# Layout of the split left-operand slots, the router's operand views, and the slot-release wait in the Scalar engine's fill routine

A Trainium2 kernel in raw Bass, reviewed for correctness before it was run.

## The reference

~~~python
import numpy as np
import jax
import jax.numpy as jnp
def _softmax(x, axis=-1):
    return jax.nn.softmax(x, axis=axis)
def _gelu(x):
    return jax.nn.gelu(x, approximate=True)
def _silu(x):
    return jax.nn.silu(x)
def _sigmoid(x):
    return jax.nn.sigmoid(x)
def _layernorm(x, axis=-1, eps=1e-05):
    m = jnp.mean(x, axis=axis, keepdims=True)
    v = jnp.var(x, axis=axis, keepdims=True)
    return (x - m) / jnp.sqrt(v + eps)
def _scatter_add(tgt, idx, src, axis=0):
    return tgt.at[idx].add(src)
def _segment_sum(src, seg, n):
    return jax.ops.segment_sum(src, seg, n)
kernel_name = 'mk_flamingo_gated_d1_seqx_r4_1fc376'
def setup_inputs(seed: int=0):
    np.random.seed(seed)
    _w = jnp.asarray
    def _rec_inputs():
        import jax
        import jax.numpy as jnp
        _rk = jax.random.key(seed)
        x = -0.0002928 + 1 * jax.random.normal(jax.random.fold_in(_rk, 1), (16, 128, 1024), jnp.float32)
        _lenS = 128 - jax.random.randint(jax.random.fold_in(_rk, 7), (16,), 0, max(1, 128 // 4) + 1, jnp.int32)
        _lenS2 = 128 - jax.random.randint(jax.random.fold_in(_rk, 8), (16,), 0, max(1, 128 // 4) + 1, jnp.int32)
        _ctx_4096P = jax.random.normal(jax.random.fold_in(_rk, 11), (16, 16, 1024), jnp.float32)
        _ctx_4096c = jax.random.dirichlet(jax.random.fold_in(_rk, 511), 0.3 * jnp.ones((16,), jnp.float32), (16, 128))
        _ctx_4096t = jnp.einsum('bsk,bkd->bsd', _ctx_4096c, _ctx_4096P)
        _ctx_4096t = _ctx_4096t * jax.lax.rsqrt(jnp.mean(jnp.square(_ctx_4096t)) + 1e-12) * 0.953939
        ctx_4096 = -2.8382e-05 + 0.999851 * (_ctx_4096t + 0.3 * jax.random.normal(jax.random.fold_in(_rk, 611), (16, 128, 1024), jnp.float32))
        _validS = jnp.arange(128)[None, :] < _lenS[:, None]
        _validS2 = jnp.arange(128)[None, :] < _lenS2[:, None]
        _causal = jnp.tril(jnp.ones((128, 128), dtype=bool))
        mask_1x1xSxS2_ff0 = jnp.where(jnp.ones((1, 1, 128, 128), dtype=bool), 0.0, -1000000000.0).astype(jnp.float32)
        _g = jax.random.normal(jax.random.fold_in(_rk, 9001), (2, 1), jnp.float32)
        _g = jnp.sign(_g) * jnp.maximum(jnp.abs(_g), 1.0) + (_g == 0) * 1.0
        g_xattn = _g[0]
        g_ffn = _g[1]
        return (x, ctx_4096, mask_1x1xSxS2_ff0, g_xattn, g_ffn)
    x, ctx_4096, mask_1x1xSxS2_ff0, g_xattn, g_ffn = _rec_inputs()
    def _L0_xattn_setup():
        import jax, jax.numpy as jnp
        import numpy as np
        NUM_HEADS = 32
        NUM_KV_HEADS = 8
        HEAD_DIM = 128
        HIDDEN = 1024
        EPS = 1e-05
        def rmsnorm(x, w, eps=EPS):
            xf = x.astype(jnp.float32)
            var = jnp.mean(xf * xf, axis=-1, keepdims=True)
            return w * (xf * jax.lax.rsqrt(var + eps)).astype(x.dtype)
        key = jax.random.key(seed)
        ks = jax.random.split(key, 10)
        B, Q, KV = (1, 256, 1601)
        s = 1.0 / np.sqrt(HIDDEN)
        return {'hidden_states': jax.random.normal(ks[0], (B, Q, HIDDEN), jnp.float32), 'cross_attention_states': jax.random.normal(ks[1], (B, KV, HIDDEN), jnp.float32), 'attention_mask': jnp.zeros((B, 1, Q, KV), jnp.float32), 'q_proj_w': jax.random.normal(ks[2], (NUM_HEADS * HEAD_DIM, HIDDEN), jnp.float32) * s, 'k_proj_w': jax.random.normal(ks[3], (NUM_KV_HEADS * HEAD_DIM, HIDDEN), jnp.float32) * s, 'v_proj_w': jax.random.normal(ks[4], (NUM_KV_HEADS * HEAD_DIM, HIDDEN), jnp.float32) * s, 'o_proj_w': jax.random.normal(ks[5], (HIDDEN, NUM_HEADS * HEAD_DIM), jnp.float32) * s, 'q_norm_w': jnp.ones((HEAD_DIM,), jnp.float32), 'k_norm_w': jnp.ones((HEAD_DIM,), jnp.float32)}
    _L0_xattn_all = _L0_xattn_setup()
    _L0_xattn_in = {k: v for k, v in _L0_xattn_all.items() if k in ('q_proj_w', 'k_proj_w', 'v_proj_w', 'o_proj_w', 'q_norm_w', 'k_norm_w')}
    del _L0_xattn_all
    def _L0_ffn_setup():
        import jax, jax.numpy as jnp
        import numpy as np
        BATCH, SEQ, D = (2, 512, 1024)
        K, TOPK, RANK = (64, 16, 16)
        ALPHA = 32.0
        SCALING = ALPHA / RANK
        key = jax.random.key(seed)
        k1, k2, k3, k4 = jax.random.split(key, 4)
        x = jax.random.normal(k1, (BATCH, SEQ, D), dtype=jnp.float32)
        A = jax.random.normal(k2, (K, RANK, D), dtype=jnp.float32) * 0.02
        B = jax.random.normal(k3, (K, D, RANK), dtype=jnp.float32) * 0.02
        Wr = jax.random.normal(k4, (K, D), dtype=jnp.float32) * 0.02
        return {'x': x, 'A': A, 'B': B, 'Wr': Wr}
    _L0_ffn_all = _L0_ffn_setup()
    _L0_ffn_in = {k: v for k, v in _L0_ffn_all.items() if k in ('A', 'B', 'Wr')}
    del _L0_ffn_all
    return {'x': x, 'ctx_4096': ctx_4096, 'mask_1x1xSxS2_ff0': mask_1x1xSxS2_ff0, 'g_xattn': g_xattn, 'g_ffn': g_ffn, 'L0_xattn_q_proj_w': _L0_xattn_in['q_proj_w'], 'L0_xattn_k_proj_w': _L0_xattn_in['k_proj_w'], 'L0_xattn_v_proj_w': _L0_xattn_in['v_proj_w'], 'L0_xattn_o_proj_w': _L0_xattn_in['o_proj_w'], 'L0_xattn_q_norm_w': _L0_xattn_in['q_norm_w'], 'L0_xattn_k_norm_w': _L0_xattn_in['k_norm_w'], 'L0_ffn_A': _L0_ffn_in['A'], 'L0_ffn_B': _L0_ffn_in['B'], 'L0_ffn_Wr': _L0_ffn_in['Wr']}
def reference(x, ctx_4096, mask_1x1xSxS2_ff0, g_xattn, g_ffn, L0_xattn_q_proj_w, L0_xattn_k_proj_w, L0_xattn_v_proj_w, L0_xattn_o_proj_w, L0_xattn_q_norm_w, L0_xattn_k_norm_w, L0_ffn_A, L0_ffn_B, L0_ffn_Wr):
    import jax
    import jax.numpy as jnp
    def _L0_xattn_ref(hidden_states, cross_attention_states, attention_mask, q_proj_w, k_proj_w, v_proj_w, o_proj_w, q_norm_w, k_norm_w):
        import jax, jax.numpy as jnp
        import numpy as np
        NUM_HEADS = 32
        NUM_KV_HEADS = 8
        HEAD_DIM = 128
        HIDDEN = 1024
        EPS = 1e-05
        def rmsnorm(x, w, eps=EPS):
            xf = x.astype(jnp.float32)
            var = jnp.mean(xf * xf, axis=-1, keepdims=True)
            return w * (xf * jax.lax.rsqrt(var + eps)).astype(x.dtype)
        B, Q, _ = hidden_states.shape
        KV = cross_attention_states.shape[1]
        n_rep = NUM_HEADS // NUM_KV_HEADS
        q = (hidden_states @ q_proj_w.T).reshape(B, Q, NUM_HEADS, HEAD_DIM).transpose(0, 2, 1, 3)
        k = (cross_attention_states @ k_proj_w.T).reshape(B, KV, NUM_KV_HEADS, HEAD_DIM).transpose(0, 2, 1, 3)
        v = (cross_attention_states @ v_proj_w.T).reshape(B, KV, NUM_KV_HEADS, HEAD_DIM).transpose(0, 2, 1, 3)
        q = rmsnorm(q, q_norm_w)
        k = jnp.repeat(k, n_rep, axis=1)
        v = jnp.repeat(v, n_rep, axis=1)
        k = rmsnorm(k, k_norm_w)
        scale = 1.0 / np.sqrt(HEAD_DIM)
        scores = jnp.einsum('bhqd,bhkd->bhqk', q, k) * scale + attention_mask
        attn = jax.nn.softmax(scores.astype(jnp.float32), axis=-1).astype(q.dtype)
        out = jnp.einsum('bhqk,bhkd->bhqd', attn, v)
        out = out.transpose(0, 2, 1, 3).reshape(B, Q, NUM_HEADS * HEAD_DIM)
        return out @ o_proj_w.T
    def _L0_ffn_ref(x, A, B, Wr):
        import jax, jax.numpy as jnp
        import numpy as np
        BATCH, SEQ, D = (2, 512, 1024)
        K, TOPK, RANK = (64, 16, 16)
        ALPHA = 32.0
        SCALING = ALPHA / RANK
        prefix = x.shape[:-1]
        xf = x.reshape(-1, x.shape[-1])
        N = xf.shape[0]
        scores = xf @ Wr.T
        top_vals, top_idx = jax.lax.top_k(scores, TOPK)
        gates = jax.nn.softmax(top_vals, axis=-1)
        G = jnp.zeros((N, K), xf.dtype).at[jnp.arange(N)[:, None], top_idx].set(gates)
        h = jnp.einsum('nd,krd->nkr', xf, A)
        out = jnp.einsum('nkr,kdr->nd', h * G[:, :, None], B)
        return (out * SCALING).reshape(*prefix, -1)
    x = x + jnp.tanh(g_xattn[0]) * _L0_xattn_ref(_layernorm(x, axis=-1), ctx_4096, mask_1x1xSxS2_ff0, L0_xattn_q_proj_w, L0_xattn_k_proj_w, L0_xattn_v_proj_w, L0_xattn_o_proj_w, L0_xattn_q_norm_w, L0_xattn_k_norm_w)
    x = x + jnp.tanh(g_ffn[0]) * _L0_ffn_ref(_layernorm(x, axis=-1), L0_ffn_A, L0_ffn_B, L0_ffn_Wr)
    return x
_drawn_inputs = setup_inputs
def setup_inputs(seed=0):
    import zlib
    import numpy as np
    out = dict(_drawn_inputs(seed))
    spreads = {'L0_xattn_q_norm_w': (1.0, 0.2), 'L0_xattn_k_norm_w': (1.0, 0.2)}
    factors = {'L0_ffn_Wr': 2.851}
    for name, (base, spread) in spreads.items():
        noise = np.random.default_rng([zlib.crc32(name.encode()), seed]).standard_normal(out[name].shape)
        drawn = base * np.exp(spread * noise) if base else spread * noise
        out[name] = jnp.asarray(drawn.astype(out[name].dtype))
    for name, factor in factors.items():
        out[name] = (out[name] * factor).astype(out[name].dtype)
    return out
~~~

## The kernel before

This version deadlocked:

~~~text
DeadlockException: Deadlock detected!
simulate(): machine quiescent with 18 timeline(s) still parked — deadlock:
  core 0 I-13550: parked on SemWait { wait: SyncWait { sync_type: semaphore, id: 115, ant_name: Some("t_lo_done"), wait_mode: sem_ge_imm, wait_value: Some(60), wait_reg: None }, receive_overhead_ns: 12 }
  core 0 I-1471: parked on SemWait { wait: SyncWait { sync_type: semaphore, id: 122, ant_name: Some("s_lo_done"), wait_mode: sem_ge_imm, wait_value: Some(567), wait_reg: None }, receive_overhead_ns: 0 }
  core 0 I-20323: parked on SemWait { wait: SyncWait { sync_type: semaphore, id: 198, ant_name: Some("rt_done"), wait_mode: sem_ge_imm, wait_value: Some(1), wait_reg: None }, receive_overhead_ns: 4 }
  core 0 I-25909: parked on SemWait { wait: SyncWait { sync_type: semaphore, id: 114, ant_name: Some("t_hi_done"), wait_mode: sem_ge_imm, wait_value: Some(60), wait_reg: None }, receive_overhead_ns: 7 }
  core 0 I-25912: parked on DeviceAcquire { device: Engine { engine: DVE, component: WAIT_STAGE }, role: OTHER, parts: DeviceParts { mask: 65535, mode: 0 } }
  core 0 I-30182: parked on SemWait { wait: SyncWait { sync_type: semaphore, id: 188, ant_name: Some("f_seeded"), wait_mode: sem_ge_imm, wait_value: Some(15), wait_reg: None }, receive_overhead_ns: 35 }
  core 0 I-30183: parked on DeviceAcquire { device: Engine { engine: Pool, component: WAIT_STAGE }, role: OTHER, parts: DeviceParts { mask: 65535, mode: 0 } }
[cut]
~~~

Parts that the change does not touch are left out, as marked.

~~~python
import concourse.bass as bass
from concourse import mybir
from contextlib import ExitStack
FP32 = mybir.dt.float32
FP32R = mybir.dt.float32r
ALU = mybir.AluOpType
ACT = mybir.ActivationFunctionType
AX = mybir.AxisListType
P = 128
S = 128
BATCHES = 16
HIDDEN = 1024
HALF = 512
HEADS, KV_HEADS, HEAD_DIM = 32, 8, 128
EXPERTS, RANK, TOPK = 64, 16, 16
EPS = 1e-5
LOWEST = -3.0e38
PAIRS = 8
SEVEN = (0, 1, 2, 3, 4, 5, 6)
BANK_OF = (0, 1, 2, 3, 0, 2, 3)
KV0, QA0, DRAIN0, O0, A0, B0, ENTRIES = 0, 16, 48, 50, 82, 90, 98
class Entry:
    def __init__(self, e):
        self.e, self.ks = e, SEVEN
        if e < QA0:
            self.tau = e // 8
            if e == 0:
                self.ks = (0, 4, 2, 3, 1, 5, 6)
        elif e < DRAIN0:
            self.tau = 2 + (e - QA0) // 16
        elif e < O0:
            self.tau, self.ks = None, ()
        elif e < A0:
            self.tau = 4 + (e - O0) // 8
        elif e < B0:
            self.tau = 8
        else:
            self.tau = 9
TAUS = 10
TOKEN_SETS = (2, 3)
FILL_POSITIONS = (4, 5, 6, 7, 9, 10, 11)
FILL_POSITIONS_QUERY = (2, 4, 5, 6, 7, 8, 9)
class Plan:
    def __init__(self):
# ... lines 45 to 51 left out
        for entry in self.entries:
            e = entry.e
            self.beat0.append(beat)
            beat += len(entry.ks) or 7
            if entry.ks:
                self.order[e] = loads
                loads += 1
# ... lines 59 to 61 left out
                self.last_of_set[entry.tau] = e
            self.sums.append(sums)
            for k in self.a_order(e):
                fills += 1
                self.fill[e, k] = fills
                self.slot_free[e, k] = last_user.get(k, 0)
            for k in entry.ks:
                products += 1
                self.prod[e, k] = products
# ... lines 71 to 74 left out
                last_user[k] = products
        self.t_order = {t: SEVEN for t in range(TAUS)}
        self.t_order[0] = (0, 4, 2, 3, 1, 5, 6)
        self.t_due = {}
        for t in range(1, TAUS):
            start = self.beat0[self.last_of_set[t - 1]]
            for k, at in zip(self.t_order[t], FILL_POSITIONS_QUERY if t in (3, 4) else FILL_POSITIONS):
                self.t_due.setdefault(start + at, []).append((t, k))
    def a_order(self, e):
        entry = self.entries[e]
        if e == 0:
            return (0, 4, 6, 2, 1, 3, 5)
        return SEVEN if entry.ks else ()
    def t_fill(self, t, k):
        return 7 * t + self.t_order[t].index(k) + 1
    def next(self, e):
        e += 1
        while e < ENTRIES and not self.entries[e].ks:
            e += 1
        return e if e < ENTRIES else None
    def beats(self, e):
        return range(self.beat0[e], self.beat0[e] + (len(self.entries[e].ks) or 7))
def lay_out(i):
    import numpy as np
    def stationary(rows):
        w = rows.reshape(-1, 2, P, 2, 4, P).transpose(0, 5, 1, 3, 4, 2)
        w = w.reshape(-1, P, 2, 2, HALF)
        return np.stack([w[:, :, 0, 0], w[:, :, 1, 0], w[:, :, 1, 1], w[:, :, 0, 1]], axis=2)
    def moving(w):
        t = w.reshape(2, HALF, 2, 4, P).transpose(2, 0, 4, 3, 1).reshape(2, 2, P, 4 * HALF)
        return np.stack([t[0, 0], t[1, 0], t[0, 1], t[1, 1]])
    def pairs(rows):
        return rows.reshape(2, 2, 4, *rows.shape[1:]).swapaxes(1, 2).reshape(PAIRS, 2, *rows.shape[1:])
    wk, wv, wo = i["L0_xattn_k_proj_w"], i["L0_xattn_v_proj_w"], i["L0_xattn_o_proj_w"]
    w_b = i["L0_ffn_B"].transpose(1, 0, 2).reshape(HIDDEN, EXPERTS * RANK)
    sets = [np.concatenate([wk[HALF * s:HALF * s + HALF], wv[HALF * s:HALF * s + HALF]]) for s in range(2)]
    sets += [wo[:, HIDDEN * c:HIDDEN * c + HIDDEN] for c in range(4)] + [i["L0_ffn_A"].reshape(HIDDEN, HIDDEN), w_b]
    wr = i["L0_ffn_Wr"].reshape(EXPERTS, 2, 4, P).transpose(3, 1, 2, 0)
# ... lines 113 to 124 left out
class Declared:
    def __init__(self, nc, arrays):
        def arg(name):
            return nc.dram_tensor(f"in_{name}", arrays[name].shape, FP32, kind="ExternalInput").ap()
        def scratch(name, *shape):
            return nc.dram_tensor(name, shape, FP32).ap()
        self.x, self.ctx, self.w_q, self.w_r = (arg(k) for k in ("x", "ctx", "w_q", "w_r"))
        self.sets = arg("sets")
        self.mask, self.norm_w, self.gates, self.ident, self.eps = (arg(k) for k in ("mask", "norm_w", "gates", "ident", "eps"))
        self.combos = scratch("combos", 8, 4, P, 4 * HALF)
        self.keys = scratch("keys", 2, 2, 8, P, 4, S)
        self.values = scratch("values", 2, 2, 8, P, 4, S)
        self.xt = scratch("xt", 2, 7, 4, P, HALF)
        self.x2t = scratch("x2t", PAIRS, P, 4, HALF)
        self.heads = scratch("heads", PAIRS, 4, P, 4, 4, S)
        self.sums = scratch("sums", PAIRS, P, 4, HALF)
        self.x2 = scratch("x2", BATCHES, S, HIDDEN)
        self.gated = scratch("gated", PAIRS, P, 4, HALF)
        self.y = nc.dram_tensor("out_y", (BATCHES, S, HIDDEN), FP32, kind="ExternalOutput").ap()
class Sbuf:
    def __init__(self, nc):
        self.nc, self.at = nc, -(-nc.sbuf_base // 64) * 64
    def over(self, name, shape, at, dtype=FP32):
        return self.nc.alloc_sbuf_tensor_at(name, shape, dtype, offset=at)
    def put(self, name, shape, dtype=FP32):
        size = 4
        for n in shape[1:]:
            size *= n
        step = 64 if size >= 64 else 32
        self.at = -(-self.at // step) * step
        t = self.over(name, shape, self.at, dtype)
        self.at += -(-size // 32) * 32
        return t
    def pair(self, name, shape):
        hi = self.put(name + "_hi", shape, FP32R)
        lo = self.put(name + "_lo", shape, FP32R)
        size = 4
        for n in shape[1:]:
            size *= n
        return hi, lo, self.over(name + "_raw", shape, self.at - size)
def build(nc, d):
    with ExitStack() as ctx:
        program(nc, d, Plan(), [ctx.enter_context(nc.psum_tensor(f"bank{i}", [P, 512], FP32)) for i in range(8)],
                lambda name: ctx.enter_context(nc.semaphore(name)), ctx)
def program(nc, d, plan, bank, sem, ctx):
    m = Sbuf(nc)
    t_hi, t_lo, t_raw, s_hi, s_lo = [], [], [], [], []
    for k in SEVEN:
        hi, lo, raw = m.pair(f"t{k}", [P, 4, HALF])
        t_hi.append(hi), t_lo.append(lo), t_raw.append(raw)
    s_at = m.at = -(-m.at // 64) * 64
    for k in SEVEN:
        s_hi.append(m.put(f"s{k}_hi", [P, HALF], FP32R))
        s_lo.append(m.put(f"s{k}_lo", [P, HALF], FP32R))
    s_all = m.over("s_all", [P, 7, 2, HALF], s_at, FP32R)
    staged = m.put("staged", [P, 7, HALF])
    ev, usum = m.put("ev", [P, HALF]), m.put("usum", [P, HALF])
    ident, mask = m.put("ident", [P, P]), m.put("mask", [P, S])
    small, used = m.put("small", [P, 200]), [0]
    def columns_of(n):
        used[0] += n
        return small[:, used[0] - n:used[0]]
    nw, gates_in, eps = columns_of(2), columns_of(2), columns_of(1)
    kw, tgx, tgf, tg2 = (columns_of(1) for _ in range(4))
    k_ss, k_ln, k_seed, k_v, k_t, k_rstd = ([columns_of(4) for w in range(2)] for _ in range(6))
    q_ss, q_ln, q_seed, q_v, q_t, q_rstd = ([columns_of(4) for w in range(2)] for _ in range(6))
    nmax, rsum, rinv = ([columns_of(4) for w in range(2)] for _ in range(3))
    x_stats = [columns_of(12).rearrange("p (i s) -> p i s", i=2) for w in range(2)]
    x_mv = [columns_of(2) for w in range(2)]
    x_ln, x_seed, x_v, x_t, x_rstd = ([columns_of(1) for w in range(2)] for _ in range(5))
    g_nmax, g_sum, g_inv = (columns_of(2) for _ in range(3))
    assert used[0] <= 200
    region = m.at = -(-m.at // 64) * 64
    m.at = region
    vt = [m.put(f"v_rows{w}", [P, 4, S]) for w in range(2)]
    pc_at = m.at
    m.put("b21_room", [P, 4, HALF])
    xr = [m.put(f"x_rows{w}", [P, HIDDEN]) for w in range(2)]
    kr = [m.put(f"k_rows{w}", [P, 4, S]) for w in range(2)]
    kn = [m.put(f"k_normed{w}", [P, 4, S]) for w in range(2)]
    kt = [m.put(f"k_columns{w}", [P, 4, S]) for w in range(2)]
    xo_at = m.at
    xo = m.put("x_columns", [P, 7, 4, S])
    b11_again, b21_again = m.over("b11_again", [P, 4, HALF], xo_at), m.over("b21_again", [P, 4, HALF], pc_at)
    end = m.at
    m.at = region
    kg = [m.put(f"keys{w}", [P, 4, S]) for w in range(2)]
    qt = [m.put(f"queries{w}", [P, 4, S]) for w in range(4)]
    v_hi, v_lo, v_raw = [], [], []
    for w in range(2):
        hi, lo, raw = m.pair(f"values{w}", [P, 4, S])
        v_hi.append(hi), v_lo.append(lo), v_raw.append(raw)
    pr = [m.put(f"probs{w}", [P, 4, S]) for w in range(3)]
    ot = [m.put(f"heads{w}", [P, 2, 2, S]) for w in range(2)]
    pt_hi, pt_lo = m.put("probs_t_hi", [P, 4, 4, S], FP32R), m.put("probs_t_lo", [P, 4, 4, S], FP32R)
    end = max(end, m.at)
    m.at = region
    acc_at = m.at
    acc = [m.put(f"sums{w}", [P, 4, HALF]) for w in range(2)]
    xr2_at = m.at
    xr2 = [m.put(f"x2_rows{w}", [P, HIDDEN]) for w in range(2)]
    xo2_at = m.at
    xo2 = m.put("x2_columns", [P, 4, HALF])
    rw_at = m.at
    rw_hi, rw_lo, rw_raw = m.pair("router", [P, 2, 4, P])
    sct = m.put("router_scores_t", [P, 2 * S])
    sc, ex = m.put("router_scores", [P, 2, EXPERTS]), m.put("router_exps", [P, 2, EXPERTS])
    w2, w1 = m.put("without16", [P, 2, EXPERTS]), [m.put(f"gates_of_tokens{w}", [P, 2, EXPERTS]) for w in range(2)]
    top8, next8 = m.put("top8", [P, 2, 8]), m.put("next8", [P, 2, 8])
    end = max(end, m.at)
    ring = [m.over(f"ranks{w}", [P, HALF], acc_at + (w + 4) % 8 * HALF * 4) for w in range(8)]
    gc = m.over("gated_columns", [P, 4, HALF], xr2_at)
    yr = [[m.over("y_rows00", [P, HIDDEN], xo2_at), m.over("y_rows01", [P, HIDDEN], xo2_at + HIDDEN * 4)],
          [m.over("y_rows10", [P, HIDDEN], acc_at + 2 * HIDDEN * 4), m.over("y_rows11", [P, HIDDEN], acc_at + 3 * HIDDEN * 4)]]
    ct = [m.over(name, [P, HALF], rw_at + w * HALF * 4) for w, name in enumerate(("c22", "c12", "c21"))]
    assert end <= nc.sbuf_top, (end, nc.sbuf_top)
    const_in, gate_tanh, gate_set, kw_set = sem("const_in"), sem("gate_tanh"), sem("gate_set"), sem("kw_set")
    t_in = [sem(f"t_in{k}") for k in SEVEN]
    again_in, b12_in = [sem(f"again_in{w}") for w in range(2)], sem("b12_in")
    t_hi_done, t_lo_done, t0_combo, t0_combo_pool = sem("t_hi_done"), sem("t_lo_done"), sem("t0_combo"), sem("t0_combo_pool")
# ... lines 245 to 273 left out
    CONSTS = 5
    GATE_STEPS = 10
# ... lines 276 to 283 left out
    def tiles_at(beat, table):
        found = []
        for i in range(PAIRS):
            at = beat - plan.beat0[A0 + i + 1]
            found += [(i, t) for t in table.get(at, ())]
        return found
    GATED_AT = {2: (0, 1), 4: (2,), 5: (3,)}
    COLUMNS_AT = {4: (0, 1), 6: (2,), 7: (3,)}
    COPIED_AT = {5: (0, 1), 7: (2,), 8: (3,)}
    OUT_AT = {9: (0,)}
# ... lines 294 to 315 left out
    RESULT = ((1, 1), (0, 0), (0, 1), (1, 0))
    @block.sync
    def _(sp):
        def refill(e, k):
# ... lines 320 to 328 left out
            else:
# ... lines 330 to 334 left out
                else:
                    src = d.combos[which, {1: 0, 6: 1, 2: 2, 3: 3}[k]].rearrange("p (k c) -> p k c", k=4)
            sp.dma_start(t_raw[k][:, :, :], src).then_inc(t_in[k], 16)
        def stage(e, before):
            if before is not None:
# ... lines 340 to 342 left out
            elif e < DRAIN0:
                src = d.w_q[(e - QA0) % 16]
            elif e < A0:
                c, i = (e - O0) // 8, pair_of(e - O0)
                pieces = 4 * (16 * (i // 4) + 4 * c + 4)
                for w in range(2):
                    sp.wait_ge(ot_out[w], 16 * (pieces // 2))
                src = d.heads[i, c].rearrange("p b h q -> p b (h q)")
            elif e < B0:
                i = e - A0
                sp.wait_ge(ft_out, 16 * (i + 1))
                src = d.x2t[pair_of_output(i)]
            else:
                i = e - B0
                sp.wait_ge(h_out, 16 * (i + 1))
                src = d.gated[pair_of_output(i)]
# ... lines 359 to 418 left out
        def sums_in(q):
# ... lines 420 to 427 left out
            for w in range(2):
                half = acc[b][:, 2 * w:2 * w + 2, :]
                if q < 8:
                    sp.dma_start(half.rearrange("p c q -> p (c q)"), d.x[tiles(pair_of(q))[w]]).then_inc(acc_in[b], 16)
                else:
                    sp.dma_start(half, d.sums[pair_of(q), :, 2 * w:2 * w + 2, :]).then_inc(acc_in[b], 16)
        def finish(beat):
            for f, at in finishing(beat):
# ... lines 436 to 467 left out
        def y_rows_out(i, w):
            sp.wait_ge(y_set, 3 * i + 2 + w)
            if w == 0:
                sp.wait_ge(taken[0], plan.after[B0 + i, 4])
            sp.dma_start(d.y[tiles(pair_of_output(i))[w]], yr[i % 2][w][:, :]).then_inc(y_out[i % 2], 16)
        b_in = [d.sets[0, b].rearrange("p (k c) -> p k c", k=4) for b in range(4)]
        stage(0, None)
        sp.dma_start(t_raw[0][:, :, :], b_in[0]).then_inc(t_in[0], 16)
        sp.dma_start(t_raw[4][:, :, :], b_in[1]).then_inc(t_in[4], 16)
        sp.dma_start(t_raw[1][:, :, :], b_in[2]).then_inc(b12_in, 16)
        sp.dma_start(b11_again[:, :, :], b_in[0]).then_inc(again_in[0], 16)
        sp.dma_start(t_raw[5][:, :, :], b_in[3]).then_inc(t_in[5], 16)
        sp.dma_start(b21_again[:, :, :], b_in[1]).then_inc(again_in[1], 16)
        sp.dma_start(nw[:, :], d.norm_w).then_inc(const_in, 16)
# ... lines 482 to 487 left out
        for e in range(KV0, QA0):
            for j in SEVEN:
                refill(e, entries[e].ks[j])
                if j == 1:
                    stage(e + 1, e)
# ... lines 493 to 530 left out
        for q in range(32):
            e = O0 + q
            for j in SEVEN:
                refill(e, j)
                if j == 0 and q == 0:
# ... lines 536 to 545 left out
                finish(plan.beat0[e] + j)
        for e in range(A0, B0):
            for j in SEVEN:
                refill(e, j)
                if j == 1:
                    stage(e + 1, e)
                finish(plan.beat0[e] + j)
                gated_out(plan.beat0[e] + j)
                if e == B0 - 1 and j == 4:
                    rows2_in(0)
        for i in range(PAIRS):
            e = B0 + i
            for j in SEVEN:
                gated_out(plan.beat0[e] + j)
                if j == 1 and i < PAIRS - 1:
# ... lines 561 to 571 left out
    def _(pe):
        def part(e, k, at):
# ... lines 574 to 580 left out
            w = k
            cols = slice(at * P, at * P + P)
            start = k < 4 and at == 0
            out, high, low = out[:, :], t_hi[k][:, at, :], t_lo[k][:, at, :]
            if entry.tau in TOKEN_SETS:
                out = out.rearrange("p (a c) -> p a c", a=4)
                high = t_hi[k][:, :, at * P:at * P + P]
                low = t_lo[k][:, :, at * P:at * P + P]
            nc.tensor.matmul(out, s_hi[w][:, cols], high, start=start, stop=False, skip_group_check=True)
            nc.tensor.matmul(out, s_hi[w][:, cols], low, start=False, stop=False, skip_group_check=True)
            done = nc.tensor.matmul(out, s_lo[w][:, cols], high, start=False, stop=at == 3, skip_group_check=True)
            if at == 3:
                done.then_inc(prod, 1)
# ... lines 594 to 596 left out
        def key_columns(e, w):
# ... lines 598 to 603 left out
            done.then_inc(kt_done, 1)
        def x_columns(t, half):
            u = t // 2
            if half == 0:
                pe.wait_ge(x_norm, t + 1)
                if t % 2:
# ... lines 610 to 616 left out
            for i in range(4):
                at = (4 * half + i) * P
                done = nc.tensor.transpose(bank[6 + half][:, i * P:i * P + P], xr[t % 2][:, at:at + P], ident[:, :])
            done.then_inc(xt_done, 1)
        def query_rows(i):
# ... lines 622 to 651 left out
            blk, pair = 1 - r // 2, (w // 2) % 2
            pe.wait_ge(pt_lo_done, 4 * q + 2 * (r // 2) + 2)
            pe.wait_ge(v_lo_done, 2 * (q // 2) + (1 if blk else 2))
            if w:
                pe.wait_ge(ot_copied, w)
            else:
                pe.wait_ge(xo_act, 24)
            for i in range(2):
                a, out = 2 * (r % 2) + i, bank[7][:, i * 256:i * 256 + 256].rearrange("p (h q) -> p h q", h=2)
                heads = slice(2 * pair, 2 * pair + 2)
                nc.tensor.matmul(out, v_hi[blk][:, a, :], pt_hi[:, heads, a, :], start=True, stop=False)
                nc.tensor.matmul(out, v_hi[blk][:, a, :], pt_lo[:, heads, a, :], start=False, stop=False)
                done = nc.tensor.matmul(out, v_lo[blk][:, a, :], pt_hi[:, heads, a, :], start=False, stop=True)
            done.then_inc(pv_done, 1)
        def row_columns(i, w):
            pe.wait_ge(f_norm, 2 * i + w + 1)
            if i == PAIRS - 1 and w:
                pe.wait_ge(rt_copied, 1)
                pe.wait_ge(gate_step, 1)
            for half in range(2):
                b, rows = 4 + 2 * w + half, xr2[w]
                if i:
                    pe.wait_ge(fo_act, 4 * i - 3 + 2 * w + half)
                for c in range(4):
                    at = (4 * half + c) * P
                    done = nc.tensor.transpose(bank[b][:, c * P:c * P + P], rows[:, at:at + P], ident[:, :])
                done.then_inc(ft_done, 1)
        def finish(beat):
            for i, at in finishing(beat):
                if at == 5:
                    row_columns(i, 0)
                if at == 7:
                    row_columns(i, 1)
        def router(i):
            out = bank[score_banks(i)[0]][:, 0:2 * S].rearrange("p (b q) -> p b q", b=2)
            pe.wait_ge(s_lo_done, plan.fill[A0 + i, 6])
            if i == 0:
                pe.wait_ge(rw_lo_done, 1)
            if i < 2:
                pe.wait_ge(fo_act, 27 + 2 * i)
            else:
                pe.wait_ge(rt_copied, i)
            for half in range(2):
                for at in range(4):
                    cols = slice(at * P, at * P + P)
                    high, low = (s_all[:, 4 * half:4 * half + 3:2, b, cols] for b in range(2))
                    nc.tensor.matmul(out, rw_hi[:, half, at, :], high, start=half == 0 and at == 0, stop=False)
                    nc.tensor.matmul(out, rw_hi[:, half, at, :], low, start=False, stop=False)
                    done = nc.tensor.matmul(out, rw_lo[:, half, at, :], high, start=False, stop=half == 1 and at == 3)
            done.then_inc(rt_done, 1)
        def score_rows(i):
            b = score_banks(i)[1]
            pe.wait_ge(rt_copied, i + 1)
            if i < 2:
                pe.wait_ge(fo_act, 28 + 2 * i)
            else:
                pe.wait_ge(gate_step, GATE_STEPS * (i - 1) + 1)
            for w in range(2):
                done = nc.tensor.transpose(bank[b][:, w * P:w * P + P], sct[:, w * S:w * S + S], ident[:, :])
            done.then_inc(st_done, 1)
        def rank_columns(beat):
            for i, t in tiles_at(beat, COLUMNS_AT):
                n = 4 * i + t
                pe.wait_ge(h_gated, n + 1)
                if n < 2:
                    pe.wait_ge(fo_act, 31 + n)
                else:
                    pe.wait_ge(hc_copied, n - 1)
                for c in range(4):
                    done = nc.tensor.transpose(bank[6 + t % 2][:, c * P:c * P + P], ring[4 * (i % 2) + t][:, c * P:c * P + P], ident[:, :])
                done.then_inc(hc_done, 1)
        for e in range(KV0, QA0):
            for j, k in enumerate(entries[e].ks):
                product(e, k)
                if e and j == 0 and e == 1:
                    pe.wait_ge(const_in, 16 * CONSTS)
                if e and j == 2:
                    key_columns(e - 1, 0)
                    x_columns(e - 1, 0)
                if e and j == 3:
                    x_columns(e - 1, 1)
                if e and j == 5:
                    key_columns(e - 1, 1)
        for n in range(34):
            e = QA0 + n
            for r in range(4):
                i = 4 * (n - 1) + r
                if 0 <= i < 128:
                    query_rows(i)
                if n == 0 and r == 1:
                    key_columns(15, 0)
# ... lines 743 to 746 left out
                for t in range(7 * r, 7 * r + 7):
# ... lines 748 to 754 left out
                    if t % 7 == 4 and n >= 2:
                        weighted_values(4 * (n - 2) + r)
        for e in range(O0, A0):
            for j in SEVEN:
                product(e, j)
                finish(plan.beat0[e] + j)
        for e in range(A0, B0):
            for j in SEVEN:
                product(e, j)
                finish(plan.beat0[e] + j)
                rank_columns(plan.beat0[e] + j)
                if j == 3:
                    router(e - A0)
                if j == 4:
                    score_rows(e - A0)
        for e in range(B0, ENTRIES):
            for j in SEVEN:
                product(e, j)
                rank_columns(plan.beat0[e] + j)
    def staged_ready(engine, e, k):
        if k in (0, 6):
            engine.wait_ge(st_in, 16 * (plan.order[e] + 1))
        elif k == 4:
            engine.wait_ge(st12_in, 16 * (plan.order[e] + 1))
        else:
            engine.wait_ge(s_sum, plan.sums[e] - 4 + {2: 1, 1: 2, 3: 3, 5: 4}[k])
    def before_next(e, j):
        order, count = plan.a_order(plan.next(e)) if plan.next(e) else (), len(entries[e].ks)
        return {count - 2: order[:2], count - 1: order[2:4]}.get(j, ())
    def after_start(e, j):
        if e == 0:
            return ()
        return {0: (4, 5), 1: (6,)}.get(j, ())
    def pool_rounds(e):
        return QA0 < e <= O0
    SLOT_BEATS = ((0, 1), (2, 3), (4, 5), (6,))
    @block.scalar
    def _(act):
        def fill_t(beat):
            for tau, k in plan.t_due.get(beat, ()):
                act.wait_ge(t_in[k], 16 * (tau + (1 if k in (0, 4, 5) else 0)))
                nc.scalar.copy(t_hi[k][:, :, :], t_raw[k][:, :, :]).then_inc(t_hi_done, 1)
        def fill_s(e, ks):
            if e is None or pool_rounds(e):
                return
            if A0 < e <= B0:
                act.wait_ge(rt_done, e - A0)
            for k in ks:
                if plan.slot_free[e, k]:
                    act.wait_ge(prod, plan.slot_free[e, k])
                staged_ready(act, e, k)
                nc.scalar.copy(s_hi[k][:, :], staged[:, k, :]).then_inc(s_hi_done, 1)
        def first_product(e):
            act.wait_ge(prod, plan.prod[e, 0])
            if e:
                before = e - 1 if entries[e - 1].ks else e - 3
                act.wait_ge(taken[3], plan.after[before, 3])
                if O0 <= before < A0:
                    act.wait_ge(o_sum, 3 * (before - O0 + 1))
            nc.scalar.copy(ev[:, :], bank[0][:, :]).then_inc(taken[0], 1)
        def key_squares(e, w):
            n = 2 * e + w
            act.wait_ge(taken[3 if w else 0], plan.after[e, 6 if w else 4])
            if e:
                act.wait_ge(kt_done, n - 1)
            for g in range(4):
                done = nc.scalar.activation(kn[w][:, g, :], kr[w][:, g, :], ACT.Square, accum_out=k_ss[w][:, g:g + 1])
            done.then_inc(k_squared, 1)
            act.wait_ge(k_squared, n + 1)
            nc.scalar.activation(k_ln[w][:, :], k_ss[w][:, :], ACT.Ln, bias=eps[:, :], scale=1.0 / HEAD_DIM).then_inc(k_logged, 1)
            act.wait_ge(k_logged, n + 1)
            nc.scalar.activation(k_seed[w][:, :], k_ln[w][:, :], ACT.Exp, scale=-0.5).then_inc(k_seeded, 1)
        def key_columns(e, w):
            act.wait_ge(kt_done, 2 * e + w + 1)
            if e:
                act.wait_ge(kt_out[w], 16 * e)
            nc.scalar.activation(kt[w][:, :, :], bank[4 + w][:, :].rearrange("p (g t) -> p g t", g=4), ACT.Copy,
                                 scale=kw[:, :]).then_inc(kt_copied, 1)
        def x_seeds(t):
            w = t % 2
            act.wait_ge(x_aggr, t + 1)
            nc.scalar.activation(x_ln[w][:, :], x_mv[w][:, 1:2], ACT.Ln, bias=eps[:, :]).then_inc(x_logged, 1)
            act.wait_ge(x_logged, t + 1)
            nc.scalar.activation(x_seed[w][:, :], x_ln[w][:, :], ACT.Exp, scale=-0.5).then_inc(x_seeded, 1)
        def columns(t):
            u = t // 2
            for half in range(t % 2, 2):
                act.wait_ge(xt_done, 2 * t + half + 1)
                if t % 2 == 0 and u:
                    act.wait_ge(xt_out, 16 * u)
                to = 5 if t % 2 else 4 * half
                nc.scalar.copy(xo[:, to, :, :], bank[6 + half][:, :].rearrange("p (k q) -> p k q", k=4)).then_inc(xo_act, 1)
        def key_rows(e):
            act.wait_ge(prod, plan.prod[e, 4])
# ... lines 849 to 897 left out
        def finish(beat):
            for i, at in finishing(beat):
# ... lines 900 to 906 left out
                if at in (6, 8):
                    w = (at - 6) // 2
                    for half in range(2):
                        act.wait_ge(ft_done, 4 * i + 2 * w + half + 1)
                        if w == 0 and i:
                            act.wait_ge(ft_out, 16 * i)
                        block = {(0, 0): 0, (1, 0): 1, (1, 1): 2, (0, 1): 3}[w, half]
                        nc.scalar.copy(xo2[:, block, :], bank[4 + 2 * w + half][:, :]).then_inc(fo_act, 1)
        def router_weights():
            act.wait_ge(rw_sum, 1)
# ... lines 917 to 922 left out
        def rank_tile(i):
            act.wait_ge(prod, plan.prod[A0 + i, 4])
            if i < 2:
                act.wait_ge(f_norm, 14 + 2 * i)
# ... lines 927 to 942 left out
        def first_t(k):
# ... lines 944 to 947 left out
            else:
                act.wait_ge(t0_combo_pool, 1 if k == 1 else 2)
            nc.scalar.copy(t_hi[k][:, :, :], t_raw[k][:, :, :]).then_inc(t_hi_done, 1)
        fill_s(0, (0, 4, 6))
        first_t(0)
# ... lines 953 to 966 left out
        for e in range(KV0, QA0):
            for j in SEVEN:
                if j == 0 and e:
                    first_product(e)
# ... lines 971 to 1013 left out
        for q in range(32):
            e = O0 + q
            for j in SEVEN:
                if j == 0:
                    first_product(e)
# ... lines 1019 to 1023 left out
                if j == 3 and q == 11:
                    router_weights()
        for e in range(A0, B0):
            for j in SEVEN:
                if j == 0:
                    first_product(e)
                if j == 4:
                    router_scores(e - A0)
                    rank_tile(e - A0)
                fill_s(e, after_start(e, j))
                finish(plan.beat0[e] + j)
                if j == 6:
                    router_exps(e - A0)
                rank_columns(plan.beat0[e] + j)
                fill_s(e + 1, before_next(e, j))
                fill_t(plan.beat0[e] + j)
        for e in range(B0, ENTRIES):
            for j in SEVEN:
                if j == 0:
                    first_product(e)
# ... lines 1044 to 1048 left out
    def _(dve):
        def low(out, whole, hi):
            return nc.vector.tensor_tensor(out, whole, hi.bitcast(FP32), ALU.subtract)
        def fill_t(beat):
            for tau, k in plan.t_due.get(beat, ()):
                dve.wait_ge(t_hi_done, plan.t_fill(tau, k))
                low(t_lo[k][:, :, :], t_raw[k][:, :, :], t_hi[k][:, :, :]).then_inc(t_lo_done, 1)
        def fill_s(e, ks):
            for k in ks:
                dve.wait_ge(s_hi_done, plan.fill[e, k])
                low(s_lo[k][:, :], staged[:, k, :], s_hi[k][:, :]).then_inc(s_lo_done, 1)
        def plus(out, a, k):
            return nc.vector.tensor_tensor(out, a, bank[BANK_OF[k]][:, :], ALU.add).then_inc(taken[BANK_OF[k]], 1)
# ... lines 1062 to 1098 left out
        def x_statistics(t):
            w = t % 2
            dve.wait_ge(x_in[w], 16 * (t // 2 + 1))
            for i in range(2):
                done = nc.vector.bn_stats(x_stats[w][:, i, :], xr[w][:, i * HALF:i * HALF + HALF])
            done.then_inc(x_stat, 1)
            dve.wait_ge(x_stat, t + 1)
# ... lines 1106 to 1119 left out
        def values_low(n):
            blk = 1 - n % 2
            dve.wait_ge(v_hi_done, n + 1)
            low(v_lo[blk][:, :, :], v_raw[blk][:, :, :], v_hi[blk][:, :, :]).then_inc(v_lo_done, 1)
        def query_tile(n, j):
            e = QA0 + n
# ... lines 1126 to 1149 left out
        def probs_low(i):
            slot = 2 * ((i // 2) % 2) + (1, 0, 0, 1)[i % 4]
            dve.wait_ge(pt_hi_done, i + 1)
            low(pt_lo[:, slot, :, :], bank[5][:, :].rearrange("p (b q) -> p b q", b=4), pt_hi[:, slot, :, :]).then_inc(pt_lo_done, 1)
        def add_sums(q, k):
            b, e = pair_of(q) % 2, O0 + q
# ... lines 1156 to 1166 left out
        def rows2(f, w):
# ... lines 1168 to 1171 left out
            else:
                dve.wait_ge(taken[0], plan.after[e, 4])
                dve.wait_ge(taken[2], plan.after[e, 5])
            for half in range(2):
                done = nc.vector.bn_stats(x_stats[w][:, half, :], acc[b][:, 2 * w + half, :])
            done.then_inc(f_stat, 1)
            dve.wait_ge(f_stat, n + 1)
# ... lines 1179 to 1196 left out
        def router_weights():
            dve.wait_ge(rw_hi_done, 1)
            low(rw_lo[:, :, :, :], rw_raw[:, :, :, :], rw_hi[:, :, :, :]).then_inc(rw_lo_done, 1)
        def rank_tile(i, t):
            w = 4 * (i % 2) + t
# ... lines 1202 to 1204 left out
            else:
                dve.wait_ge(hc_done, 4 * (i - 2) + t + 1)
            (result22 if t == 0 else result12 if t == 2 else result21)(A0 + i, ring[w][:, :])
        def choose(i, part):
            step, gates = GATE_STEPS * i, w1[i % 2]
# ... lines 1210 to 1249 left out
        def y_rows(i, j):
            b, e = i % 2, B0 + i
            left, right = slice(0, HALF), slice(HALF, HIDDEN)
            if j == 3:
                dve.wait_ge(x2_in[b], 32 * (i // 2 + 1))
# ... lines 1255 to 1270 left out
        def first_t(k):
# ... lines 1272 to 1275 left out
            dve.wait_ge(t_hi_done, plan.t_fill(0, k))
            low(t_lo[k][:, :, :], t_raw[k][:, :, :], t_hi[k][:, :, :]).then_inc(t_lo_done, 1)
        fill_s(0, (0, 4, 6))
        first_t(0)
# ... lines 1280 to 1282 left out
        dve.wait_ge(again_in[0], 16)
        nc.vector.tensor_tensor(t_raw[2][:, :, :], t_raw[1][:, :, :], b11_again[:, :, :], ALU.add).then_inc(t0_combo, 1)
        fill_s(0, (3, 5))
        dve.wait_ge(t_in[5], 16)
        nc.vector.tensor_tensor(t_raw[3][:, :, :], t_raw[5][:, :, :], t_raw[1][:, :, :], ALU.add).then_inc(t0_combo, 1)
        first_t(2)
        first_t(3)
# ... lines 1290 to 1296 left out
        for e in range(KV0, QA0):
            for j in SEVEN:
                if j == 0 and e:
                    key_rows(e - 1)
# ... lines 1301 to 1418 left out
    def _(pool):
# ... lines 1420 to 1428 left out
        def sums(e):
# ... lines 1430 to 1439 left out
            nc.gpsimd.tensor_tensor(staged[:, 5, :], staged[:, 4, :], staged[:, 1, :], ALU.add).then_inc(s_sum, 1)
        def fill_s(e, ks):
            for k in ks:
                pool.wait_ge(prod, plan.slot_free[e, k])
                staged_ready(pool, e, k)
                nc.gpsimd.tensor_copy(s_hi[k][:, :], staged[:, k, :]).then_inc(s_hi_done, 1)
        def combos(e):
            for which, step in combo_steps(e):
# ... lines 1448 to 1522 left out
        pool.wait_ge(again_in[0], 16)
        nc.gpsimd.tensor_tensor(t_raw[1][:, :, :], t_raw[3][:, :, :], b11_again[:, :, :], ALU.add).then_inc(t0_combo_pool, 1)
        pool.wait_ge(again_in[1], 16)
        pool.wait_ge(t0_combo_pool, 1)
        nc.gpsimd.tensor_tensor(t_raw[6][:, :, :], b21_again[:, :, :], t_raw[1][:, :, :], ALU.add).then_inc(t0_combo_pool, 1)
        for e in range(KV0, QA0):
            for j in SEVEN:
# ... lines 1530 to 1589 left out
~~~

## The change

The high and low FP32R parts of the seven left-operand slots become two tensors, `s_hi_all` and `s_lo_all`, and each slot is a slice of them. The router reads its four slots as strided views of the same tensors, so the overlaid `s_all` alias is no longer needed. The Scalar engine's `fill_s` now waits for the router's earlier pass only when it has slots to fill. The wait still guards every overwrite, and beats that fill nothing no longer stall.

~~~diff
--- before.py
+++ after.py
@@ -167,17 +167,14 @@
         program(nc, d, Plan(), [ctx.enter_context(nc.psum_tensor(f"bank{i}", [P, 512], FP32)) for i in range(8)],
                 lambda name: ctx.enter_context(nc.semaphore(name)), ctx)
 def program(nc, d, plan, bank, sem, ctx):
     m = Sbuf(nc)
-    t_hi, t_lo, t_raw, s_hi, s_lo = [], [], [], [], []
+    t_hi, t_lo, t_raw = [], [], []
     for k in SEVEN:
         hi, lo, raw = m.pair(f"t{k}", [P, 4, HALF])
         t_hi.append(hi), t_lo.append(lo), t_raw.append(raw)
-    s_at = m.at = -(-m.at // 64) * 64
-    for k in SEVEN:
-        s_hi.append(m.put(f"s{k}_hi", [P, HALF], FP32R))
-        s_lo.append(m.put(f"s{k}_lo", [P, HALF], FP32R))
-    s_all = m.over("s_all", [P, 7, 2, HALF], s_at, FP32R)
+    s_hi_all, s_lo_all = m.put("s_hi", [P, 7, HALF], FP32R), m.put("s_lo", [P, 7, HALF], FP32R)
+    s_hi, s_lo = [s_hi_all[:, k, :] for k in SEVEN], [s_lo_all[:, k, :] for k in SEVEN]
     staged = m.put("staged", [P, 7, HALF])
     ev, usum = m.put("ev", [P, HALF]), m.put("usum", [P, HALF])
     ident, mask = m.put("ident", [P, P]), m.put("mask", [P, S])
     small, used = m.put("small", [P, 200]), [0]
@@ -693,9 +690,9 @@
                 pe.wait_ge(rt_copied, i)
             for half in range(2):
                 for at in range(4):
                     cols = slice(at * P, at * P + P)
-                    high, low = (s_all[:, 4 * half:4 * half + 3:2, b, cols] for b in range(2))
+                    high, low = (s[:, 4 * half:4 * half + 3:2, cols] for s in (s_hi_all, s_lo_all))
                     nc.tensor.matmul(out, rw_hi[:, half, at, :], high, start=half == 0 and at == 0, stop=False)
                     nc.tensor.matmul(out, rw_hi[:, half, at, :], low, start=False, stop=False)
                     done = nc.tensor.matmul(out, rw_lo[:, half, at, :], high, start=False, stop=half == 1 and at == 3)
             done.then_inc(rt_done, 1)
@@ -796,9 +793,9 @@
                 nc.scalar.copy(t_hi[k][:, :, :], t_raw[k][:, :, :]).then_inc(t_hi_done, 1)
         def fill_s(e, ks):
             if e is None or pool_rounds(e):
                 return
-            if A0 < e <= B0:
+            if ks and A0 < e <= B0:
                 act.wait_ge(rt_done, e - A0)
             for k in ks:
                 if plan.slot_free[e, k]:
                     act.wait_ge(prod, plan.slot_free[e, k])
~~~

## The check

The check is the build for the chip, then a run in the instruction-level simulator with its race detector on. The run must end, and the outputs must be finite and agree with the reference within bounds. The ways it can end:

A. it passes
B. a data race: two accesses to the same memory (SBUF, PSUM or DRAM) that nothing orders, a PSUM bank conflict among them
C. a semaphore race: a wait that different increments can meet, or an increment or clear that is not ordered with a wait and can change what the wait sees
D. deadlock or hang: instructions wait on each other for ever, whether the build finds the cycle, the simulator stops, or the run times out
E. NaN or inf turns up in an output or on the way
F. wrong values: finite, but they differ from the reference by more than the check allows
G. a read of memory that was never written or still holds another tile's data, or an access out of bounds
H. the build refuses the kernel: no space, an operand or instruction that the hardware rules do not allow, or a check of the builder such as low-precision accumulation
I. the chip stops the program with an error

## The review, before the run

**The old stall.** Fills number 7 per entry: 16 + 32 + 32 entries give 560, so `plan.fill[A0, 6]` is 567.
- At A0, j=0, the Scalar engine reached `fill_s(e + 1, before_next(e, j))` with an empty `ks` and still waited for `rt_done` 1.
- `router(0)` runs after `product(A0, 3)` and needs `s_lo_done` 567. Slot 6 is filled at A0, j=1, and T part 3 (`t_fill(8, 3)` = 60) at j=0 behind that wait.
- This matches the parked waits: 567, 60, 60 and `rt_done` 1.

**With `if ks and A0 < e <= B0`.**
- At A0, j=0 the engine fills slots 4 and 5, then T part 3. At j=1 it fills slot 6, at j=2 T part 4 and at j=3 T part 5.
- PE can then issue `product(A0, 3)` and `router(0)`. Fills for A0+1 come at j=5 (slots 0, 1) and j=6 (slots 2, 3).
- Their wait for `rt_done` 1 is met by a router issued after `product(A0, 3)`, and nothing PE needs before it lies past that wait. The same holds up to B0, which waits for 8.

**Slot overwrite against router reads.** Every non-empty fill for A0+1 to B0 still waits for the previous router. The Vector engine's `s_lo` write waits on `s_hi_done`, so it is ordered through the Scalar engine. The router starts only after fill 6 of its own entry, the last in `a_order`. Skipping the wait on an empty list exposes no write.

**PE waits in the newly reached region.**
- `router(0)` needs `fo_act` 27 and `score_rows(0)` needs 28. These are the w=1 copies of finish 6, made without any `rt_done` wait, apparently at A0, j=1.
- `row_columns(7, 1)` reuses those banks after `rt_copied` 1 and `gate_step` 1.
- `router(1)` and `score_rows(1)` wait for 29 and 30, the banks of `row_columns(7, 0)`. Rank columns wait for 31 and 32, then `hc_copied` n-1, two tiles back. The bank numbers agree.

**Scalar order at j=4.** `router_scores(0)` and `rank_tile(0)` come before `finish` and T part 6. `rank_tile` needs `prod[A0, 4]`, whose slot 4 and T part 4 are already filled. There is no cycle in the visible code.

**Layout.** The slots still take 7·2·2048 = 28672 bytes per partition, so later offsets do not grow.
- `s_hi_all[:, k, :]` is a `[P, HALF]` view. Slicing a view again is already done with `small`, and `bitcast` on a sliced view with `pt_hi`.
- `4 * half:4 * half + 3:2` gives slots 0, 2 and then 4, 6, as before. The moving operand is `[P, 2, 128]` and matches `out`.
- Partitions stay in dim 0, and 256 fp32 columns fit a bank.

**Router accumulation.** The first matmul has start and the last has stop. No other group visibly opens in that bank meanwhile, so the zero-region rule of the Trainium skill's PSUM page is kept.

**Router values.** Slot 2 comes from Pool's `sums`, apparently A21-A22. The 128 stationary columns for 64 experts, with `rw_sum`, suggest weights adjusted for it. The change leaves this alone, but the weight code is cut, so the algebra is unproven. The hi/lo triple product should give near-fp32 scores.

**Least trusted.** The Vector and Pool loops over A0..B0 are cut, including `choose`, the order of its `gate_step` increments against `router_exps` at j=6, and reuse of `sct`. The earlier run stopped before that region, so a second circular wait or a missing order could surface. If the Vector engine put its j=6 `fill_s` ahead of the choose step that `router_exps` needs, it would lock. The overlays `ring` on `acc` and `yr` on `acc` and `xo2` are also first exercised there, and `ct` on `rw` from B0 on. The visible waits `f_norm` 14+2i, `hc_done` and `rt_done` fit them.

Chances: A 0.56, B 0.10, C 0.03, D 0.14, E 0.02, F 0.09, G 0.03, H 0.02, I 0.01.

Forecast: A

## The result

The version passed the check. It also gave the right result on a Trainium2 chip.

## Why

**The old cycle, in code order.** The Scalar engine's trip e = A0, j = 0 runs `fill_s(e, after_start(e, j))`, then `finish`, then `fill_s(e + 1, before_next(e, j))`, then `fill_t`. `before_next` returns `()` at j = 0, because with seven parts only j = 5 and j = 6 have entries. The old guard still ran `act.wait_ge(rt_done, e - A0)` with e = A0 + 1, a wait for 1.

Behind that wait lay T part 3 of set 8. `t_fill(8, 3)` is 7·8 + 3 + 1 = 60, and `FILL_POSITIONS` puts it at the first beat of A0. The Vector engine waits for `t_hi_done` 60 before it gives `t_lo_done` 60. On the Tensor engine `product(e, j)` for j = 3 stands before `router(e - A0)`, the only visible source of `rt_done`.

So the Scalar engine waited for the router, the router stood behind product 3, and product 3 needed data from behind the Scalar engine's wait. Slot 6 closes a second cycle: it is filled at j = 1, and the router itself waits for `plan.fill[A0 + i, 6]`, which is 567 for i = 0. The parked list holds `rt_done` 1, `t_hi_done` 60, `t_lo_done` 60 and `s_lo_done` 567. It does not name the engine of each semaphore wait.

**Why the new guard ends it.** With `if ks and A0 < e <= B0:` the first wait for `rt_done` 1 in `fill_s` comes at j = 5. By then T part 3 (j = 0) and slot 6 (j = 1) have been issued. The Tensor engine's `router` at j = 3 can finish first. The last such wait is for 8, met by the eight routers of A0..B0-1.

**What orders the overwrites.** For slots 4 and 6, products 4 and 6 follow the router on the Tensor engine, so the `prod` wait on `slot_free` would cover the router's reads too. Products 0 and 2 come before the router, so the `slot_free` waits do not cover its reads of slots 0 and 2. `rt_done` does. The Scalar engine also passes `act.wait_ge(prod, plan.prod[A0 + i, 4])` in `rank_tile` at j = 4, before the copies at j = 5 and j = 6, and product 4 follows the router. So where `rank_tile` stands now, the narrowed wait repeats an order that is already there. The low halves follow the same order, since the Vector engine first waits for `s_hi_done`.

**Layout.** The slots take 14 · 2048 = 28672 bytes both before and after. `s[:, 4 * half:4 * half + 3:2, cols]` picks slots 0 and 2, then 4 and 6, exactly as the `s_all` view did. Swapping `s_hi_all` and `s_lo_all` in that generator would have kept the shapes legal and made the router's scores less exact: `rw_lo` would meet the low part in place of the high part (not run).

**What the runs settle.** The earlier run stopped with `rt_done` 1 unmet. The changed version ends, raises no race and gives the right values. Both edits were made together, so no run shows that the layout change was needed. No run shows that the `s_all` overlay would have passed either, because the earlier run never completed a router pass. The Vector and Pool code for A0..B0 is left out, so its freedom from a further cycle rests on the passing runs alone.

## On a chip

A simulator pass leaves open faults that depend on real timing. This kernel also gave the right result on a Trainium2 chip, which closes the question for that run. Nothing shown says how many chip runs were made.

## The review in hindsight

The forecast was right. The deciding step was placing the empty-list wait at j = 0 ahead of T part 3 and slot 6, then noting that fills for A0+1 begin only at j = 5: "Their wait for `rt_done` 1 is met by a router issued after `product(A0, 3)`".

One step is looser than it reads. "This matches the parked waits" sets `s_lo_done` 567 beside the router. In code order the Tensor engine meets product 3 before the router, so it would already have been held on T part 3. The message names no engine for the 567 wait, so it may belong to another one. The cycle stands without it.

The review also did not say for which slots the `slot_free` wait misses the router's reads. The order of products 0, 2, 4 and 6 around `router` shows that these are slots 0 and 2, which `rt_done` covers and the `prod` wait in `rank_tile` covers again.

## What to carry to other kernels

When a helper takes a list of work and opens with a semaphore wait, check every call that passes an empty list: the wait still stalls that engine and everything behind it. Compare the beat of the wait with the beat at which the signalling engine can first reach its increment, and list what that engine needs from behind the wait. When such a wait is narrowed, find the overwrite that depends on it and confirm that the wait still precedes it.
